# A change to a kernel

A Trainium2 kernel in raw Bass. Each change is traced through the code before it is run; then its result is given, and at the end why.

## The inputs

From the reference program:

~~~python
kernel_name = 'mk_xattn_seq_d2_seqx_r4_954af4'
~~~

The reference program's inputs, by name, type and shape:

~~~text
x: float32 [16, 256, 512]
ctx_2048: float32 [16, 256, 512]
mask_1x1xSxS2_fc1: float32 [1, 1, 256, 256]
mask_Bx1xSxS2_ff1: float32 [16, 1, 256, 256]
L0_xattn_ln1_s: float32 [512]
L0_xattn_ln1_b: float32 [512]
L0_xattn_w_qkv: float32 [512, 1536]
L0_xattn_b_qkv: float32 [1536]
L0_xattn_w_ao: float32 [512, 512]
L0_xattn_b_ao: float32 [512]
L0_xattn_ln2_s: float32 [512]
L0_xattn_ln2_b: float32 [512]
L0_xattn_w_q: float32 [512, 512]
L0_xattn_b_q: float32 [512]
L0_xattn_w_kv: float32 [512, 1024]
L0_xattn_b_kv: float32 [1024]
L0_xattn_w_co: float32 [512, 512]
L0_xattn_b_co: float32 [512]
L0_xattn_ln3_s: float32 [512]
L0_xattn_ln3_b: float32 [512]
L0_xattn_w1: float32 [512, 2048]
L0_xattn_b1: float32 [2048]
L0_xattn_w2: float32 [2048, 512]
L0_xattn_b2: float32 [512]
L1_xattn_ln1_w: float32 [512]
L1_xattn_ln1_b: float32 [512]
L1_xattn_ln2_w: float32 [512]
L1_xattn_ln2_b: float32 [512]
L1_xattn_maa_x: float32 [512]
L1_xattn_maa_w: float32 [512]
L1_xattn_maa_k: float32 [512]
L1_xattn_maa_v: float32 [512]
L1_xattn_maa_r: float32 [512]
L1_xattn_maa_g: float32 [512]
L1_xattn_maa_w1: float32 [512, 160]
L1_xattn_maa_w2: float32 [5, 32, 512]
L1_xattn_time_decay: float32 [512]
L1_xattn_decay_w1: float32 [512, 64]
L1_xattn_decay_w2: float32 [64, 512]
L1_xattn_faaaa: float32 [32, 16, 1]
L1_xattn_Wr: float32 [512, 512]
L1_xattn_Wk: float32 [512, 512]
L1_xattn_Wv: float32 [512, 512]
L1_xattn_Wg: float32 [512, 512]
L1_xattn_Wo: float32 [512, 512]
L1_xattn_gn_w: float32 [512]
L1_xattn_gn_b: float32 [512]
L1_xattn_fmaa_k: float32 [512]
L1_xattn_fmaa_r: float32 [512]
L1_xattn_fWk: float32 [512, 512]
L1_xattn_fWr: float32 [512, 512]
L1_xattn_fWv: float32 [512, 512]
~~~

## The kernel

This version passes the check below. Parts that the changes do not touch are left out, as marked.

~~~python
from contextlib import ExitStack
import concourse.bass as bass
import numpy as np
from concourse import mybir
F32 = mybir.dt.float32
F32R = mybir.dt.float32r
ALU = mybir.AluOpType
ACT = mybir.ActivationFunctionType
AX = mybir.AxisListType.X
P = 128
B, T, C = 16, 256, 512
KC = C // P
TC = T // P
# ... lines 14 to 17 left out
RH, RS = 32, 16
# ... lines 19 to 33 left out
class Units:
# ... lines 35 to 39 left out
        for name, _, reader in uses:
# ... lines 41 to 44 left out
    def emptied(self, it, name):
        per = self.per[self.reader(name)]
        return it * per + (per + self.order[name])
    def emptied_last(self, it, name):
        return it * self.per[self.reader(name)] + self.order[name]
    def reader(self, name):
# ... lines 51 to 53 left out
    def before(self, it, name):
        here = self.at[name]
        same = [u for u in self.uses if u[1] == self.unit(name)]
        k = same.index(self.uses[here])
        last = same[k - 1]
        per = self.per[last[2]]
        return last[2], it * per + (self.order[last[0]] + (per if k else 0))
def col(cols, name, c):
    return cols[:, COL_AT[name] + c:COL_AT[name] + c + 1]
def layernorm_stats(nc, x, stats, mv, ve):
    for tc in range(TC):
        nc.vector.bn_stats(stats[:, tc, :], x[:, tc, :])
    nc.vector.drain()
    for tc in range(TC):
        nc.vector.bn_aggr(mv[:, tc, :], stats[:, tc, :])
    nc.vector.drain()
    return nc.vector.tensor_scalar(ve[:, :], mv[:, :, 1], EPS, None, ALU.add)
def layernorm_apply(nc, x, mv, rstd, xhat):
    for tc in range(TC):
        last = nc.vector.tensor_scalar(xhat[:, tc, :], x[:, tc, :], mv[:, tc, 0:1], rstd[:, tc:tc + 1],
                                       ALU.subtract, ALU.mult)
    return last
def attention_phase(nc, d, w, dsem, cross):
# ... lines 77 to 79 left out
    LT = 3
    FILLS = {0: ["k2", "ctx2"], 1: ["q3"], 2: ["k3"], 4: ["ctx3"], 5: ["v0"],
             6: ["v1"] + (["encT0", "encT1"] if cross else []), 7: ["lnT0", "lnT1", "out0"], 8: ["out1", "ctx0"], 9: ["q0"],
             10: ["k0"], 11: ["q1"], 12: ["k1", "ctx1"], 15: ["q2"]}
    PART = {"attn": ("k2", "q3", "k3", "v0", "v1", "ctx0", "ctx1"), "lag": ("ctx2", "ctx3", "out0", "out1"),
            "front": ("encT0", "encT1", "lnT0", "lnT1", "q0", "k0", "q1", "k1", "q2")}
    PART_OF = {name: part for part, names in PART.items() for name in names}
    SHIFT = {"attn": 0, "lag": -1, "front": 1}
    units = Units([(name, i % 4, "act" if name in ("lnT0", "lnT1") else "dve")
                   for i, name in enumerate(name for n in range(NH) for name in FILLS.get(n, []))])
    with ExitStack() as ctx:
        def sb(name, *shape, dtype=F32):
            return ctx.enter_context(nc.sbuf_tensor(tag + name, list(shape), dtype))
        def split(name, *shape):
            return sb(name + "_high", *shape, dtype=F32R), sb(name + "_low", *shape, dtype=F32R)
        def sem(name):
            return ctx.enter_context(nc.semaphore(tag + name))
        x_in = sb("x_in", P, TC, C)
# ... lines 98 to 109 left out
        weights = {n: split("w_" + n, P, KC, C) for n in ("q", "k", "v", "o")}
# ... lines 111 to 121 left out
        mv = sb("mv", P, TC, 2)
# ... lines 123 to 128 left out
        row_loaded, x_loaded, xb_loaded = sem("row_loaded"), sem("x_loaded"), sem("xb_loaded")
        enc_loaded, mask_loaded, out_stored = sem("enc_loaded"), sem("mask_loaded"), sem("out_stored")
        mask_released = sem("mask_released")
        filled = sem("filled")
        emptied = {"act": sem("emptied_act"), "dve": sem("emptied_dve")}
        stats_ready, rstd_ready, xhat_ready = sem("stats_ready"), sem("rstd_ready"), sem("xhat_ready")
# ... lines 135 to 162 left out
        def iterations(engine, body):
            body(-1, ("front",))
            body(0, ("attn", "front"))
            with engine.Fori(1, B - 1) as k:
                body(k, ("attn", "lag", "front"))
            body(B - 1, ("attn", "lag"))
            body(B, ("lag",))
        with nc.Block() as block:
# ... lines 171 to 238 left out
            def _(pool):
# ... lines 240 to 242 left out
                def body(k, parts):
                    for n in range(NH):
                        if n == 1 and "lag" in parts:
                            pool.wait_ge(xb_loaded, 16 * k)
                            nc.gpsimd.tensor_tensor(xb[:, :, :], xb[:, :, :],
                                                    row_out[:, :].unsqueeze(1).to_broadcast([P, TC, C]),
                                                    ALU.add).then_inc(xb_ready, 1)
                        kk, h = behind(k, n, 1)
                        if ("lag" if n < 1 else "attn") in parts:
                            pool.wait_ge(rsum_ready, head(kk, h))
                            nc.gpsimd.tensor_tensor(prob[:, h % 4, :, :], prob[:, h % 4, :, :],
                                                    rsums[:, h, :].unsqueeze(2).to_broadcast([P, TC, T]),
                                                    ALU.mult).then_inc(prob_ready, 1)
                        if n == 5 and "front" in parts:
                            pool.wait_ge(stats_ready, k + 2)
                            nc.gpsimd.tensor_tensor(rstd[:, :], ve[:, :], w["neghalf"][:, :],
                                                    ALU.pow).then_inc(rstd_ready, 1)
                iterations(pool, body)
            @block.scalar
            def _(act):
# ... lines 263 to 294 left out
                def body(k, parts):
                    for n in range(NH):
                        if "attn" in parts:
                            act.wait_ge(t_ready, head(k, n))
                            for tc in range(TC):
                                op = nc.scalar.activation(prob[:, n % 4, tc, :], t[:, n % 2, tc, :], ACT.Exp,
                                                          bias=tmin[:, n, tc:tc + 1], scale=-1.0,
                                                          accum_out=psums[:, n, tc:tc + 1])
                            op.then_inc(exp_done, 1)
                        kk, h = behind(k, n, LT)
                        if ("lag" if n < LT else "attn") in parts:
                            act.wait_ge(pt_filled, head(kk, h))
                            g = h // HPC
                            if not first(kk) or g >= 2:
                                act.wait_ge(pv_done, kk * (NH // HPC) + (g - 1))
                            nc.scalar.copy(probT[:, h % (2 * HPC), :, :], ps_t[:, h % 2, :, :]).then_inc(pt_copied, 1)
                        for name in FILLS.get(n, []):
                            if name not in SPLIT and units.reader(name) == "dve":
                                continue
                            if PART_OF[name] in parts:
                                move(k, name)
                            else:
                                nc.scalar.drain()
                                act.sem_inc(high_ready if name in SPLIT else emptied["act"], 1)
                iterations(act, body)
            @block.vector
            def _(dve):
# ... lines 322 to 377 left out
                def body(k, parts):
                    if cross and "attn" in parts:
                        take_mask(k)
                    for n in range(NH):
# ... lines 382 to 394 left out
                        kk, h = behind(k, n, 1)
# ... lines 396 to 410 left out
            def _(pe):
# ... lines 412 to 419 left out
                def fill(k, name):
# ... lines 421 to 423 left out
                    if what in ("encT", "lnT"):
# ... lines 425 to 428 left out
                        src = x_in if what == "lnT" else enc
# ... lines 430 to 450 left out
                    else:
                        kk = k + SHIFT[PART_OF[name]]
# ... lines 453 to 466 left out
                def body(k, parts):
                    for n in range(NH):
                        if "attn" in parts:
                            m, g = n // HPC, n % HPC
                            if m % 2 == 0:
                                pe.wait_ge(stacked[g], 16 * 3 * (k * 2 + (m // 2 + 1)))
                            if not first(k) or n >= 2:
                                pe.wait_ge(s_read, head(k, n - 2))
                            for tc in range(TC):
                                op = nc.tensor.matmul(ps_s[:, n % 2, tc, :], stack[:, 0, g, m, tc * P:(tc + 1) * P],
                                                      stack[:, 1, g, m, :], start=True, stop=True)
                            op.then_inc(s_filled, 1)
                        kk, h = behind(k, n, LT)
                        if ("lag" if n < LT else "attn") in parts:
                            pe.wait_ge(prob_ready, head(kk, h))
                            if not first(kk) or h >= 2:
                                pe.wait_ge(pt_copied, head(kk, h - 2))
                            for kc in range(TC):
                                for tc in range(TC):
                                    op = nc.tensor.transpose(ps_t[:, h % 2, kc, tc * P:(tc + 1) * P],
                                                             prob[:, h % 4, tc, kc * P:(kc + 1) * P], w["ident"][:, :])
                            op.then_inc(pt_filled, 1)
                        for name in FILLS.get(n, []):
                            reader, value = units.before(k + 1, name)
                            pe.wait_ge(emptied[reader], value)
                            if PART_OF[name] in parts:
                                fill(k, name)
                            else:
                                nc.tensor.drain()
                                pe.sem_inc(filled, 1)
                iterations(pe, body)
def phase_b(nc, d, w, dsem):
    with ExitStack() as ctx:
        def sb(name, *shape):
            return ctx.enter_context(nc.sbuf_tensor("b_" + name, list(shape), F32))
        def sem(name):
            return ctx.enter_context(nc.semaphore("b_" + name))
        units = Units([("lnT0", 0, "act"), ("lnT1", 1, "act")] +
                      [(f"up{i}", (i + 2) % 6, "act") for i in range(FC // 2)] +
                      [("down0", 6, "dve"), ("down1", 7, "dve")])
        NU = FC // 2
        x_in = sb("x_in", P, TC, C)
        xb = sb("xb", P, TC, C)
        x4 = sb("x4", P, TC, C)
        xhat = sb("xhat", P, TC, C)
# ... lines 512 to 516 left out
        mv = sb("mv", P, TC, 2)
# ... lines 518 to 521 left out
        row_loaded, x_loaded, x4_stored = sem("row_loaded"), sem("x_loaded"), sem("x4_stored")
        filled = sem("filled")
        emptied = {"act": sem("emptied_act"), "dve": sem("emptied_dve")}
        stats_ready, rstd_ready, xhat_ready = sem("stats_ready"), sem("rstd_ready"), sem("xhat_ready")
# ... lines 526 to 529 left out
        with nc.Block() as block:
# ... lines 531 to 549 left out
            def _(pool):
                pool.wait_ge(row_loaded, 16)
                def inverse_deviation(k):
                    pool.wait_ge(stats_ready, k)
                    nc.gpsimd.tensor_tensor(rstd[:, :], ve[:, :], w["neghalf"][:, :], ALU.pow).then_inc(rstd_ready, 1)
# ... lines 555 to 634 left out
            def _(pe):
                def unit(it, name):
                    reader, value = units.before(it, name)
                    pe.wait_ge(emptied[reader], value)
                    return ps[:, units.unit(name), :]
                with pe.Fori(0, B) as it:
                    pe.wait_ge(xhat_ready, it + 1)
# ... lines 642 to 665 left out
                            op = nc.tensor.matmul(u, act2[:, m, tc * P:(tc + 1) * P], w["w2"][:, m, :],
                                                  start=(m == 0), stop=(m == FC - 1))
                        op.then_inc(filled, 1)
# ... lines 669 to 678 stand in the diff
    units = Units([(name, i % 2, reader) for i, (name, reader) in enumerate(order)])
    STEP_OF = {name: n for n in FILLS for name, _ in FILLS[n]}
    with ExitStack() as ctx:
        def sb(name, *shape, dtype=F32):
            return ctx.enter_context(nc.sbuf_tensor("c_" + name, list(shape), dtype))
        def sem(name):
            return ctx.enter_context(nc.semaphore("c_" + name))
        state1 = sb("state1", P, KC)
        xaT = sb("xaT", P, KC, T + 1)
        sx = sb("sx", P, KC, T)
        xmix = sb("xmix", P, 2, KC, T)
        x_in = xmix[:, 0, :, :].rearrange("p (t a) n -> p t (a n)", t=TC)
# ... lines 691 to 694 left out
        vh, vl = sb("vh", P, 2, KC, T, dtype=F32R), sb("vl", P, 2, KC, T, dtype=F32R)
        bonusT = sb("bonusT", P, 2, KC, T)
        g2T = sb("g2T", P, 2, KC, T)
        s0 = sb("s0", P, 2, KC, RS)
        S = sb("S", P, 2, KC, T)
        zh, zl = sb("zh", P, 2, KC, T, dtype=F32R), sb("zl", P, 2, KC, T, dtype=F32R)
        ba, bb, bc = sb("ba", P, KC, T), sb("bb", P, KC, T), sb("bc", P, KC, T)
# ... lines 702 to 709 stand in the diff
        norm = {n: (sb(n + "_stats", P, TC, 6), sb(n + "_mv", P, TC, 2), sb(n + "_ve", P, TC), sb(n + "_rstd", P, TC))
                for n in ("ln1", "ln2")}
        NG = TC * RH
        gmean, gvar, grstd, gtmp = sb("gmean", P, NG), sb("gvar", P, NG), sb("grstd", P, NG), sb("gtmp", P, NG)
        spread, gather = sb("spread", P, RS, P, dtype=F32R), sb("gather", P, P + RS - 1, dtype=F32R)
        w = {**w, **{n: sb(n, P, KC, C) for n in LATE_C}}
        acc = ctx.enter_context(nc.psum_tensor("c_acc", [P, KC, T], F32))
        vb = ctx.enter_context(nc.psum_tensor("c_vb", [P, KC, T], F32))
        ps = ctx.enter_context(nc.psum_tensor("c_ps", [P, 2, KC * T], F32))
        spread_loaded, spread_ready = sem("spread_loaded"), sem("spread_ready")
        late_loaded, zeros_ready = sem("late_loaded"), sem("zeros_ready")
        x_loaded, x5_loaded, s0_loaded, out_stored = sem("x_loaded"), sem("x5_loaded"), sem("s0_loaded"), sem("out_stored")
        filled = sem("filled")
        emptied = {"act": sem("emptied_act"), "dve": sem("emptied_dve")}
        stats_ready = {n: sem(n + "_stats_ready") for n in norm}
        rstd_ready = {n: sem(n + "_rstd_ready") for n in norm}
        xhat_ready = {n: sem(n + "_xhat_ready") for n in norm}
        shift_ready, xj_ready, ruk_ready, vh_ready = sem("shift_ready"), sem("xj_ready"), sem("ruk_ready"), sem("vh_ready")
# ... lines 728 to 730 left out
        summed, acc_read = sem("summed"), sem("acc_read")
        yc_ready, sq_ready, gvar_ready, gdev_ready, zn_ready = (
            sem("yc_ready"), sem("sq_ready"), sem("gvar_ready"), sem("gdev_ready"), sem("zn_ready"))
# ... lines 734 to 736 left out
        def channels(name):
            return ps[:, units.unit(name), :].rearrange("p (c n) -> p c n", c=KC)
# ... lines 739 to 743 left out
            return [x[:, 2 * i:2 * i + 2, :].rearrange("p c n -> p (c n)") for i in range(2)]
        def step(k, n):
            return k * RS + (n + 1)
# ... lines 747 to 757 stand in the diff
            @block.sync
            def _(sp):
                sp.sem_inc(out_stored, 16)
                def load_front(s):
                    sp.dma_start(x_in[:, :, :], x_d[s]).then_inc(x_loaded, 16)
                    sp.dma_start(state1[:, :], d["state_cols"][s][:, 1, :]).then_inc(x_loaded, 16)
                def load_s0(s, par):
                    sp.dma_start(s0[:, par, :, :], d["s0"][s]).then_inc(s0_loaded, 16)
                load_front(0)
                load_s0(0, 0)
                sp.dma_start(xcT[:, 0, 0:P + RS - 1], d["gather"]).then_inc(spread_loaded, 16)
# ... lines 769 to 772 left out
                def body(k, parts, par):
                    if "back" in parts:
                        sp.wait_ge(out_stored, 16 * k)
                        sp.dma_start(x5[:, :, :], x_d[k - 1]).then_inc(x5_loaded, 16)
                        sp.dma_start(state0[:, :], d["state_cols"][k - 1][:, 0, :]).then_inc(x5_loaded, 16)
# ... lines 778 to 798 stand in the diff
                nc.gpsimd.memset(tT[:, :, :], 0.0)
                nc.gpsimd.memset(wT[:, :, :, 0:1], 0.0).then_inc(zeros_ready, 1)
                def inverse_deviation(name, count):
                    _, _, ve, rstd = norm[name]
# ... lines 803 to 812 stand in the diff
                                                    ALU.mult).then_inc(z_ready, 1)
                        if "front" in parts:
                            for i, name in enumerate(MIX):
                                if STEP_OF["m" + name] == n:
                                    pool.wait_ge(emptied["dve"], units.emptied(k + 1, "m" + name))
                                    xj = xmix[:, (i + 1) % 2, :, :]
                                    nc.gpsimd.tensor_tensor(xj, xj, xaT[:, :, 1:T + 1], ALU.add).then_inc(xj_ready, 1)
                        if n == STEP_OF["o"] and "back" in parts:
                            inverse_deviation("ln2", k)
                iterations(pool, body)
            @block.scalar
            def _(act):
                act.wait_ge(zeros_ready, 1)
                act.sem_inc(emptied["act"], units.per["act"])
# ... lines 827 to 829 left out
                nc.scalar.copy(gather[:, :], xcT[:, 0, 0:P + RS - 1]).then_inc(spread_ready, 1)
# ... lines 831 to 836 left out
                def move(k, name, par):
                    other = 1 - par
# ... lines 839 to 855 left out
                    elif name == "dec1":
                        act.wait_ge(filled, units.filled(k + 1, name))
                        nc.scalar.activation(decT[:, :], channels(name)[0:DD, 0, :], ACT.Tanh).then_inc(emptied["act"], 1)
                    elif name == "dec2":
                        if not (isinstance(k, int) and k < 1):
                            act.wait_ge(scanned, k * RS)
# ... lines 862 to 865 left out
                        nc.scalar.drain()
                        nc.scalar.activation(wT[:, other, :, 1:T], wT[:, other, :, 1:T], ACT.Exp,
                                             scale=-1.0).then_inc(emptied["act"], 1)
                    elif name == "k":
                        act.wait_ge(filled, units.filled(k + 1, name))
                        nc.scalar.copy(kT[:, other, :, :], channels(name)).then_inc(emptied["act"], 1)
                    elif name == "r":
                        if not (isinstance(k, int) and k < 1):
                            act.wait_ge(z_ready, k * RS)
                        act.wait_ge(filled, units.filled(k + 1, name))
                        nc.scalar.copy(rT[:, other, :, :], channels(name)).then_inc(emptied["act"], 1)
                    elif name == "bonus":
                        act.wait_ge(filled, units.filled(k + 1, name))
                        nc.scalar.copy(bonusT[:, other, :, :], channels(name)).then_inc(emptied["act"], 1)
# ... lines 880 to 888 stand in the diff
                            op = nc.scalar.activation(zT[:, c, :], channels(name)[:, c, :], ACT.Identity,
                                                      bias=col(w["cols"], "gn_b", c), scale=col(w["cols"], "gn_w", c))
                        op.then_inc(emptied["act"], 1)
                    elif name == "xcT":
                        act.wait_ge(x5_loaded, 32 * k)
                        act.wait_ge(filled, units.filled(k + 1, name))
                        shifted(name, xcT, state0, "rln2_w", "rln2_b").then_inc(emptied["act"], 1)
                    elif name == "kk":
                        act.wait_ge(filled, units.filled(k + 1, name))
                        nc.scalar.activation(kkT[:, :, :], channels(name), ACT.Relu).then_inc(emptied["act"], 1)
                        nc.scalar.drain()
                        nc.scalar.activation(kkT[:, :, :], kkT[:, :, :], ACT.Square).then_inc(kk_ready, 1)
# ... lines 901 to 903 left out
                def body(k, parts, par):
                    for n in range(STEPS):
                        if n < RS and "wkv" in parts:
                            if n == 0:
                                act.wait_ge(s0_loaded, 16 * k + 16)
                            if not first(k) or n >= 2:
                                act.wait_ge(zl_ready, step(k, n - 2))
                            nc.scalar.copy(S[:, n % 2, :, 0], s0[:, par, :, n]).then_inc(a0_ready, 1)
                        if 1 <= n <= RS and "wkv" in parts:
                            act.wait_ge(z_ready, step(k, n - 1))
# ... lines 914 to 919 stand in the diff
                        for name, reader in FILLS.get(n, []):
                            if PART_OF.get(name, "front") in parts:
                                move(k, name, par)
                            elif reader == "act":
                                nc.scalar.drain()
                                act.sem_inc(emptied["act"], 1)
                iterations(act, body)
            @block.vector
            def _(dve):
                dve.sem_inc(emptied["dve"], units.per["dve"])
                dve.sem_inc(g_used, 1)
# ... lines 931 to 934 left out
                def shift(src, dst, mixes):
                    nc.vector.tensor_tensor(dst[:, :, :], src[:, :, 0:T], src[:, :, 1:T + 1], ALU.subtract)
                    nc.vector.drain()
                    for x, mix, ready in mixes:
                        for c in range(KC):
                            op = nc.vector.scalar_tensor_tensor(x[:, c, :], dst[:, c, :], col(w["cols"], mix, c),
                                                                src[:, c, 1:T + 1], ALU.mult, ALU.add)
                        op.then_inc(ready, 1)
                def mix(k, name):
                    dve.wait_ge(filled, units.filled(k + 1, "m" + name))
                    for c in range(KC):
                        op = nc.vector.scalar_tensor_tensor(xmix[:, (MIX.index(name) + 1) % 2, c, :],
                                                            channels("m" + name)[:, c, :],
# ... lines 948 to 958 stand in the diff
                    if n == STEP_OF["r"]:
                        dve.wait_ge(emptied["act"], units.emptied(k + 1, "r"))
                        for c in range(KC):
                            op = nc.vector.scalar_tensor_tensor(bonusT[:, other, c, :], rT[:, other, c, :],
# ... lines 963 to 976 stand in the diff
                        dve.wait_ge(filled, units.filled(k + 1, "y"))
                        nc.vector.reduce_sum(gmean[:, :], groups(tokens("y")), axis=AX)
                        nc.vector.drain()
                        nc.vector.tensor_scalar(gmean[:, :], gmean[:, :], 1.0 / RS, None, ALU.mult)
                        nc.vector.drain()
                        nc.vector.tensor_tensor(groups(by_token(yc)), groups(tokens("y")), over_group(gmean),
                                                ALU.subtract)
                        nc.vector.drain()
                        dve.sem_inc(emptied["dve"], 1)
                        dve.sem_inc(yc_ready, 1)
                    if n == 1:
                        dve.wait_ge(sq_ready, k)
                        nc.vector.reduce_sum(gvar[:, :], groups(by_token(sq)), axis=AX)
                        nc.vector.drain()
                        nc.vector.tensor_scalar(gvar[:, :], gvar[:, :], 1.0 / RS, EPS, ALU.mult,
                                                ALU.add).then_inc(gvar_ready, 1)
                    if n == 3:
                        dve.wait_ge(gdev_ready, k)
                        nc.vector.reciprocal(grstd[:, :], grstd[:, :])
                        nc.vector.drain()
                        nc.vector.tensor_tensor(gtmp[:, :], grstd[:, :], grstd[:, :], ALU.mult)
                        nc.vector.drain()
                        nc.vector.tensor_tensor(gtmp[:, :], gtmp[:, :], gvar[:, :], ALU.mult)
                        nc.vector.drain()
                        nc.vector.tensor_scalar(gtmp[:, :], gtmp[:, :], -0.5, 1.5, ALU.mult, ALU.add)
                        nc.vector.drain()
                        nc.vector.tensor_tensor(grstd[:, :], grstd[:, :], gtmp[:, :], ALU.mult)
                        nc.vector.drain()
                        nc.vector.tensor_tensor(groups(by_token(yc)), groups(by_token(yc)), over_group(grstd),
                                                ALU.mult).then_inc(zn_ready, 1)
                    if n == STEP_OF["zT"]:
                        dve.wait_ge(emptied["act"], units.emptied(k + 1, "zT"))
                        nc.vector.tensor_tensor(zT[:, :, :], zT[:, :, :], g2T[:, other, :, :], ALU.mult).then_inc(g_used, 1)
                    if n == STEP_OF["o"]:
                        dve.wait_ge(x5_loaded, 32 * k)
                        dve.wait_ge(filled, units.filled(k + 1, "o"))
                        nc.vector.scalar_tensor_tensor(x5[:, :, :], tokens("o"), 0.5, x5[:, :, :], ALU.mult,
                                                       ALU.add).then_inc(emptied["dve"], 1)
                        nc.vector.drain()
                        layernorm_stats(nc, x5, *ln2[:3]).then_inc(stats_ready["ln2"], 1)
                    if n == STEP_OF["o"] + 1:
                        dve.wait_ge(rstd_ready["ln2"], k)
                        layernorm_apply(nc, x5, ln2[1], ln2[3], by_token(xhat)).then_inc(xhat_ready["ln2"], 1)
                    if n == STEP_OF["xcT"]:
                        dve.wait_ge(emptied["act"], units.emptied(k + 1, "xcT"))
                        shift(xcT, sxc, [(xk2, "fmaa_k", shift2_ready), (xr2, "fmaa_r", shift2_ready)])
                    if n == STEP_OF["kv"]:
                        dve.wait_ge(emptied["act"], units.emptied(k + 1, "rr"))
                        dve.wait_ge(filled, units.filled(k + 1, "kv"))
                        nc.vector.scalar_tensor_tensor(by_token(gated), by_token(rrt), 1.0, tokens("kv"), ALU.add,
                                                       ALU.mult).then_inc(emptied["dve"], 1)
# ... lines 1028 to 1049 stand in the diff
                                dve.wait_ge(zl_ready, step(k, n - 2))
                            nc.vector.tensor_tensor(S[:, n % 2, :, 1:T], kT[:, par, :, 0:T - 1], vb[:, :, 0:T - 1],
                                                    ALU.mult).then_inc(a_ready, 1)
                            nc.vector.drain()
                            dve.wait_ge(a0_ready, step(k, n))
                            nc.vector.tensor_tensor_scan(flat(S[:, n % 2, :, :]), flat(wT[:, par, :, :]),
                                                         flat(S[:, n % 2, :, :]), 0.0, ALU.mult,
                                                         ALU.add).then_inc(scanned, 1)
                        if 1 <= n <= RS and "wkv" in parts:
                            dve.wait_ge(zh_ready, step(k, n - 1))
# ... lines 1060 to 1066 stand in the diff
                        if "front" in parts:
                            front(k, n, other)
                        if "back" in parts:
                            back(k, n, other)
                        for name, reader in FILLS.get(n, []):
                            if reader == "dve" and PART_OF.get(name, "front") not in parts:
                                nc.vector.drain()
                                dve.sem_inc(emptied["dve"], 1)
                iterations(dve, body)
            @block.tensor
            def _(pe):
                pe.wait_ge(dsem["c"], 16 * len(WEIGHTS_C))
                pe.wait_ge(zeros_ready, 1)
                def to_channel_layout(name, src):
                    for c in range(KC):
                        for tc in range(TC):
# ... lines 1083 to 1108 stand in the diff
                    elif name == "t":
                        pe.wait_ge(shift_ready, k + 2)
                        for n0, n in ((0, P), (P, DM)):
                            for c in range(KC):
                                op = nc.tensor.matmul(u[0:n, n0 // P, :], w["maa_w1"][:, c, n0:n0 + n],
                                                      xmix[:, 0, c, :], start=(c == 0), stop=(c == KC - 1))
# ... lines 1115 to 1121 left out
                    elif name == "dec1":
                        pe.wait_ge(xj_ready, NMIX * k + (NMIX + 1))
                        for c in range(KC):
                            op = nc.tensor.matmul(u[0:DD, 0, :], w["decay_w1"][:, c, :], xmix[:, 1, c, :],
                                                  start=(c == 0), stop=(c == KC - 1))
                    elif name == "dec2":
                        pe.wait_ge(emptied["act"], units.emptied(k + 1, "dec1"))
                        for c in range(KC):
# ... lines 1130 to 1140 stand in the diff
                            op = nc.tensor.matmul(to, w["same_head"][:, :], src, start=True, stop=True)
                    elif name == "y":
                        pe.wait_ge(acc_read, k)
                        for tc in range(TC):
                            for c in range(KC):
                                op = nc.tensor.transpose(tokens(name)[:, tc, c * P:(c + 1) * P],
                                                         yT[:, c, tc * P:(tc + 1) * P], w["ident"][:, :])
                    elif name == "zT":
                        pe.wait_ge(zn_ready, k)
                        op = to_channel_layout(name, by_token(yc))
# ... lines 1151 to 1170 stand in the diff
                            if n == 0:
                                pe.wait_ge(spread_ready, 2)
                                pe.wait_ge(emptied["dve"], units.emptied_last(k + 1, "v"))
                            if not first(k) or n >= 1:
                                pe.wait_ge(a_ready, step(k, n - 1))
                            for to, high, low in zip(halves(vb), halves(vh[:, par, :, :]), halves(vl[:, par, :, :])):
                                nc.tensor.matmul(to, spread[:, n, :], high, start=True, stop=False)
                                op = nc.tensor.matmul(to, spread[:, n, :], low, start=False, stop=True)
                            op.then_inc(vb_filled, 1)
                        j = n - 2
                        if j >= 0 and "wkv" in parts:
                            pe.wait_ge(zl_ready, step(k, j))
                            if j == 0 and not first(k):
                                pe.wait_ge(acc_read, k)
                            pick = gather[:, RS - 1 - j:RS - 1 - j + P]
                            for to, high, low in zip(halves(acc), halves(zh[:, j % 2, :, :]), halves(zl[:, j % 2, :, :])):
                                nc.tensor.matmul(to, pick, high, start=(j == 0), stop=False)
# ... lines 1188 to 1200 stand in the diff
             "Wo": (KC, C), "fWk": (KC, C)}
LATE_C = ("fWr", "fWv")
def build_program(nc, d, out):
    with ExitStack() as ctx:
        def sb(name, *shape):
            return ctx.enter_context(nc.sbuf_tensor("w_" + name, list(shape), F32))
# ... lines 1207 to 1269 left out
~~~

## The check

Each version is built for the chip and then run in the instruction-level simulator with its race detector on. The run must end, and the outputs must be finite and agree with the reference within bounds. A version can fail by a data race, a semaphore race, a deadlock, NaN or inf, wrong values, a read of memory that it has not written, or a refusal by the build. The simulator fills memory that was never written with NaN and refuses most reads of bytes that still belong to an earlier tile. The race detector takes semaphore waits and drains, with what follows from them, as order. Queue order serves between TensorE's matmuls and transposes, except in the row-tile case below; on another engine it does not order a compute instruction's write after an earlier compute instruction's read, whatever the distance. It also counts as data races, when nothing orders them, two engines on one PSUM bank and 32-partition quadrant, reads included; two matmuls from different row tiles of one tiling mode into one bank and quadrant; and two Pool instructions in which different Q7 cores both read or both write the same 16 partitions, the cores being counted from each operand's start partition. A wait on an engine's compute instruction covers its earlier compute instructions. Most reads of SBUF or PSUM bytes last written under another tensor's name are refused, padding included.

## Change 1, to the kernel above

~~~diff
--- before.py
+++ after.py
@@ -669,10 +669,11 @@
 def phase_c(nc, d, out, w, dsem):
     STEPS = RS + 2
     MIX = ("w", "k", "r", "v", "g")
-    FILLS = {0: [("g", "dve"), ("y", "dve")], 1: [("xaT", "act")], 2: [("t", "act")], 3: [("mw", "dve"), ("mk", "dve")],
-             4: [("dec1", "act")], 5: [("dec2", "act"), ("zT", "act")], 6: [("k", "act")], 7: [("mr", "dve"), ("o", "dve")],
-             9: [("r", "act"), ("xcT", "act")], 10: [("mv", "dve"), ("kk", "act")], 11: [("bonus", "act")],
-             12: [("v", "dve")], 13: [("mg", "dve"), ("rr", "act")], 15: [("kv", "dve")]}
+    FILLS = {0: [("y", "dve"), ("xaT", "act")], 1: [("g", "dve")], 2: [("t", "act")], 3: [("mw", "dve"), ("mk", "dve")],
+             4: [("dec1", "act"), ("zT", "act")], 5: [("dec2", "act")], 6: [("o", "dve")], 8: [("k", "act"), ("mr", "dve")],
+             9: [("xcT", "act")], 10: [("r", "act"), ("mv", "dve")], 11: [("bonus", "act")], 12: [("kk", "act")],
+             14: [("v", "dve"), ("mg", "dve")], 16: [("rr", "act")], 17: [("kv", "dve")]}
+    BEGUN = {0: "g", 5: "o", 7: "k", 9: "r", 11: "kk", 13: "v", 15: "rr"}
     PART_OF = {"g": "wkv", "y": "back", "zT": "back", "o": "back", "xcT": "back", "kk": "back", "rr": "back",
                "kv": "back"}
     order = [f for n in range(STEPS) for f in FILLS.get(n, [])]
@@ -702,8 +703,8 @@
         x5 = sb("x5", P, TC, C)
         state0 = sb("state0", P, KC)
         xcT = sb("xcT", P, KC, T + 1)
-        yT, sxc, gated = ba, ba, ba
-        yc, xhat, xk2, kkT = bb, bb, bb, bb
+        yT, sxc = ba, ba
+        yc, xhat, xk2, kkT, gated = bb, bb, bb, bb, bb
         sq, zT, xr2, rrt = bc, bc, bc, bc
         def by_token(x):
             return x[:, :, :].rearrange("p (t a) n -> p t (a n)", t=TC)
@@ -747,11 +748,13 @@
         def first(k):
             return isinstance(k, int) and k == 0
         def iterations(engine, body):
-            body(-1, ("front",), 1)
-            body(0, ("wkv", "front"), 0)
-            with engine.Fori(1, B - 1, 2) as k:
-                body(k, ("wkv", "back", "front"), 1)
-                body(k + 1, ("wkv", "back", "front"), 0)
+            body(-1, ("front", "norm"), 1)
+            body(0, ("wkv", "front", "norm"), 0)
+            with engine.Fori(1, B - 3, 2) as k:
+                body(k, ("wkv", "back", "front", "norm"), 1)
+                body(k + 1, ("wkv", "back", "front", "norm"), 0)
+            body(B - 3, ("wkv", "back", "front", "norm"), 1)
+            body(B - 2, ("wkv", "back", "front"), 0)
             body(B - 1, ("wkv", "back"), 1)
             body(B, ("back",), 0)
         with nc.Block() as block:
@@ -778,21 +781,13 @@
                     if "front" in parts and not (isinstance(k, int) and k < 0):
                         sp.wait_ge(a0_ready, step(k, 0))
                         load_s0(k + 1, 1 - par)
-                    if not (isinstance(k, int) and k >= B - 2):
+                    if "norm" in parts:
                         sp.wait_ge(filled, units.filled(k + 1, "v"))
                         load_front(k + 2)
                     if "back" in parts:
                         sp.wait_ge(out_ready, k)
                         sp.dma_start(out_d[k - 1], x5[:, :, :]).then_inc(out_stored, 16)
-                body(-1, ("front",), 1)
-                body(0, ("wkv", "front"), 0)
-                with sp.Fori(1, B - 3, 2) as k:
-                    body(k, ("wkv", "back", "front"), 1)
-                    body(k + 1, ("wkv", "back", "front"), 0)
-                body(B - 3, ("wkv", "back", "front"), 1)
-                body(B - 2, ("wkv", "back", "front"), 0)
-                body(B - 1, ("wkv", "back"), 1)
-                body(B, ("back",), 0)
+                iterations(sp, body)
                 sp.wait_ge(out_stored, (B + 1) * 16)
             @block.gpsimd
             def _(pool):
@@ -803,10 +798,11 @@
                     pool.wait_ge(stats_ready[name], count)
                     nc.gpsimd.tensor_tensor(rstd[:, :], ve[:, :], w["neghalf"][:, 0:TC],
                                             ALU.pow).then_inc(rstd_ready[name], 1)
+                inverse_deviation("ln1", 1)
                 def body(k, parts, par):
                     for n in range(STEPS):
-                        if n == 0 and "front" in parts:
-                            inverse_deviation("ln1", k + 2)
+                        if n == RS and "norm" in parts:
+                            inverse_deviation("ln1", k + 3)
                         if n < RS and "wkv" in parts:
                             pool.wait_ge(scanned, step(k, n))
                             nc.gpsimd.tensor_tensor(S[:, n % 2, :, :], S[:, n % 2, :, :], rT[:, par, :, :],
@@ -880,9 +876,6 @@
                     elif name == "v":
                         act.wait_ge(filled, units.filled(k + 1, name))
                         nc.scalar.copy(vh[:, other, :, :], channels(name)).then_inc(vh_ready, 1)
-                    elif name == "y":
-                        act.wait_ge(yc_ready, k)
-                        nc.scalar.activation(sq[:, :, :], yc[:, :, :], ACT.Square).then_inc(sq_ready, 1)
                     elif name == "zT":
                         act.wait_ge(filled, units.filled(k + 1, name))
                         for c in range(KC):
@@ -914,6 +907,9 @@
                             if not first(k) or n >= 3:
                                 act.wait_ge(summed, step(k, n - 3))
                             nc.scalar.copy(zh[:, (n - 1) % 2, :, :], S[:, (n - 1) % 2, :, :]).then_inc(zh_ready, 1)
+                        if n == 1 and "back" in parts:
+                            act.wait_ge(yc_ready, k)
+                            nc.scalar.activation(sq[:, :, :], yc[:, :, :], ACT.Square).then_inc(sq_ready, 1)
                         if n == 2 and "back" in parts:
                             act.wait_ge(gvar_ready, k)
                             nc.scalar.activation(grstd[:, :], gvar[:, :], ACT.Sqrt).then_inc(gdev_ready, 1)
@@ -948,11 +944,19 @@
                                                             col(w["cols"], "maa_" + name, c), sx[:, c, :], ALU.add, ALU.mult)
                     op.then_inc(emptied["dve"], 1)
                 def front(k, n, other):
-                    if n == 1:
+                    if n == 0:
                         dve.wait_ge(emptied["act"], units.emptied(k + 1, "xaT"))
                         if not (isinstance(k, int) and k < 0):
                             dve.wait_ge(filled, units.filled(k, "v"))
                         shift(xaT, sx, [(xmix[:, 0, :, :], "maa_x", shift_ready)])
+                    if n == STEP_OF["v"]:
+                        dve.wait_ge(vh_ready, k + 2)
+                        dve.wait_ge(emptied["act"], units.emptied(k + 1, "bonus"))
+                        nc.vector.tensor_tensor(vl[:, other, :, :], channels("v"), vh[:, other, :, :], ALU.subtract)
+                        nc.vector.tensor_tensor(bonusT[:, other, :, :], channels("v"), bonusT[:, other, :, :],
+                                                ALU.mult)
+                        nc.vector.drain()
+                        dve.sem_inc(emptied["dve"], 1)
                     for name in MIX:
                         if n == STEP_OF["m" + name]:
                             mix(k, name)
@@ -963,14 +967,6 @@
                                                                 col(w["cols"], "faaaa", c), kT[:, other, c, :],
                                                                 ALU.mult, ALU.mult)
                         op.then_inc(ruk_ready, 1)
-                    if n == STEP_OF["v"]:
-                        dve.wait_ge(vh_ready, k + 2)
-                        dve.wait_ge(emptied["act"], units.emptied(k + 1, "bonus"))
-                        nc.vector.tensor_tensor(vl[:, other, :, :], channels("v"), vh[:, other, :, :], ALU.subtract)
-                        nc.vector.tensor_tensor(bonusT[:, other, :, :], channels("v"), bonusT[:, other, :, :],
-                                                ALU.mult)
-                        nc.vector.drain()
-                        dve.sem_inc(emptied["dve"], 1)
                 def back(k, n, other):
                     ln2 = norm["ln2"]
                     if n == 0:
@@ -1028,22 +1024,18 @@
                         nc.vector.drain()
                         nc.vector.scalar_tensor_tensor(x5[:, :, :], by_token(gated), 0.5, x5[:, :, :], ALU.mult,
                                                        ALU.add).then_inc(out_ready, 1)
+                def layernorm_begin(s):
+                    nc.vector.drain()
+                    dve.wait_ge(x_loaded, 32 * s + 32)
+                    layernorm_stats(nc, x_in, *norm["ln1"][:3]).then_inc(stats_ready["ln1"], 1)
+                def layernorm_end(s):
+                    dve.wait_ge(rstd_ready["ln1"], s + 1)
+                    layernorm_apply(nc, x_in, norm["ln1"][1], norm["ln1"][3], x_in).then_inc(xhat_ready["ln1"], 1)
+                layernorm_begin(0)
+                layernorm_end(0)
                 def body(k, parts, par):
                     other = 1 - par
-                    ln1 = norm["ln1"]
                     for n in range(STEPS):
-                        if n == 0 and "back" in parts:
-                            nc.vector.drain()
-                            dve.wait_ge(summed, k * RS)
-                            nc.vector.tensor_tensor(yT[:, :, :], acc[:, :, :], bonusT[:, other, :, :],
-                                                    ALU.add).then_inc(acc_read, 1)
-                        if n == 0 and "front" in parts:
-                            nc.vector.drain()
-                            dve.wait_ge(x_loaded, 32 * k + 64)
-                            layernorm_stats(nc, x_in, *ln1[:3]).then_inc(stats_ready["ln1"], 1)
-                        if n == 1 and "front" in parts:
-                            dve.wait_ge(rstd_ready["ln1"], k + 2)
-                            layernorm_apply(nc, x_in, ln1[1], ln1[3], x_in).then_inc(xhat_ready["ln1"], 1)
                         if n < RS and "wkv" in parts:
                             dve.wait_ge(vb_filled, step(k, n))
                             if not first(k) or n >= 2:
@@ -1060,7 +1052,16 @@
                             half = (n - 1) % 2
                             nc.vector.tensor_tensor(zl[:, half, :, :], S[:, half, :, :], zh[:, half, :, :],
                                                     ALU.subtract).then_inc(zl_ready, 1)
-                        if n == 0 and "wkv" in parts:
+                        if n == RS and "norm" in parts:
+                            layernorm_begin(k + 2)
+                        if n == RS + 1 and "norm" in parts:
+                            layernorm_end(k + 2)
+                        if n == RS + 1 and "wkv" in parts:
+                            nc.vector.drain()
+                            dve.wait_ge(summed, k * RS + RS)
+                            nc.vector.tensor_tensor(yT[:, :, :], acc[:, :, :], bonusT[:, par, :, :],
+                                                    ALU.add).then_inc(acc_read, 1)
+                        if n == STEP_OF["g"] and "wkv" in parts:
                             dve.wait_ge(th_ready, k + 1)
                             nc.vector.scalar_tensor_tensor(g2T[:, par, :, :], g2T[:, par, :, :], 1.0, channels("g"),
                                                            ALU.add, ALU.mult).then_inc(emptied["dve"], 1)
@@ -1083,26 +1084,28 @@
                             op = nc.tensor.transpose(channels(name)[:, c, tc * P:(tc + 1) * P],
                                                      src[:, tc, c * P:(c + 1) * P], w["ident"][:, :])
                     return op
-                def project(name, weights, src):
-                    for m in range(KC):
+                def part_of(count, half):
+                    return range(half * (count // 2), (half + 1) * (count // 2))
+                def project(name, weights, src, half):
+                    for m in part_of(KC, half):
                         for c in range(KC):
                             op = nc.tensor.matmul(channels(name)[:, m, :], weights[:, c, m * P:(m + 1) * P],
                                                   src[:, c, :], start=(c == 0), stop=(c == KC - 1))
                     return op
-                def project_to_tokens(name, src, weights):
-                    for tc in range(TC):
+                def project_to_tokens(name, src, weights, half):
+                    for tc in part_of(TC, half):
                         for c in range(KC):
                             op = nc.tensor.matmul(tokens(name)[:, tc, :], src[:, c, tc * P:(tc + 1) * P],
                                                   weights[:, c, :], start=(c == 0), stop=(c == KC - 1))
                     return op
-                def mixed(k, i, name):
+                def mixed(k, i, name, half):
                     pe.wait_ge(xj_ready, NMIX * k + (NMIX + i + 1))
-                    return project(name, w["W" + name], xmix[:, (i + 1) % 2, :, :])
-                def fill(k, name, other):
+                    return project(name, w["W" + name], xmix[:, (i + 1) % 2, :, :], half)
+                def fill(k, name, other, half):
                     u = channels(name)
                     if name == "g":
                         pe.wait_ge(xj_ready, NMIX * k + NMIX)
-                        op = project(name, w["Wg"], xmix[:, 1, :, :])
+                        op = project(name, w["Wg"], xmix[:, 1, :, :], half)
                     elif name == "xaT":
                         pe.wait_ge(xhat_ready["ln1"], k + 2)
                         op = to_channel_layout(name, x_in)
@@ -1130,11 +1133,11 @@
                             op = nc.tensor.matmul(u[:, c, :], w["decay_w2"][0:DD, c * P:(c + 1) * P], decT[:, :],
                                                   start=True, stop=True)
                     elif name == "k":
-                        op = mixed(k, 1, name)
+                        op = mixed(k, 1, name, half)
                     elif name == "r":
-                        op = mixed(k, 2, name)
+                        op = mixed(k, 2, name, half)
                     elif name == "v":
-                        op = mixed(k, 3, name)
+                        op = mixed(k, 3, name, half)
                     elif name == "bonus":
                         pe.wait_ge(ruk_ready, k + 2)
                         for to, src in zip(halves(u), halves(bonusT[:, other, :, :])):
@@ -1151,20 +1154,22 @@
                     elif name == "o":
                         pe.wait_ge(late_loaded, 16 * len(LATE_C))
                         pe.wait_ge(g_used, k + 1)
-                        op = project_to_tokens(name, zT, w["Wo"])
+                        op = project_to_tokens(name, zT, w["Wo"], half)
                     elif name == "xcT":
                         pe.wait_ge(xhat_ready["ln2"], k)
                         op = to_channel_layout(name, by_token(xhat))
                     elif name == "kk":
                         pe.wait_ge(shift2_ready, 2 * k - 1)
-                        op = project(name, w["fWk"], xk2)
+                        op = project(name, w["fWk"], xk2, half)
                     elif name == "rr":
                         pe.wait_ge(shift2_ready, 2 * k)
-                        op = project_to_tokens(name, xr2, w["fWr"])
+                        op = project_to_tokens(name, xr2, w["fWr"], half)
                     else:
                         pe.wait_ge(kk_ready, k)
-                        op = project_to_tokens(name, kkT, w["fWv"])
-                    op.then_inc(filled, 1)
+                        project_to_tokens(name, kkT, w["fWv"], 0)
+                        op = project_to_tokens(name, kkT, w["fWv"], 1)
+                    if half:
+                        op.then_inc(filled, 1)
                 def body(k, parts, par):
                     for n in range(STEPS):
                         if n < RS and "wkv" in parts:
@@ -1188,13 +1193,20 @@
                                 op = nc.tensor.matmul(to, pick, low, start=False, stop=(j == RS - 1))
                             op.then_inc(summed, 1)
                         for name, _ in FILLS.get(n, []):
+                            if name not in BEGUN.values():
+                                reader, value = units.before(k + 1, name)
+                                pe.wait_ge(emptied[reader], value)
+                            if PART_OF.get(name, "front") in parts:
+                                fill(k, name, 1 - par, 1)
+                            else:
+                                nc.tensor.drain()
+                                pe.sem_inc(filled, 1)
+                        if n in BEGUN:
+                            name = BEGUN[n]
                             reader, value = units.before(k + 1, name)
                             pe.wait_ge(emptied[reader], value)
                             if PART_OF.get(name, "front") in parts:
-                                fill(k, name, 1 - par)
-                            else:
-                                nc.tensor.drain()
-                                pe.sem_inc(filled, 1)
+                                fill(k, name, 1 - par, 0)
                 iterations(pe, body)
 WEIGHTS_C = {"Wk": (KC, C), "Wv": (KC, C), "Wr": (KC, C), "Wg": (KC, C), "maa_w1": (KC, NMIX * DM),
              "maa_w2": (2, C), "decay_w1": (KC, DD), "decay_w2": (C,), "same_head": (P,),
~~~

### Trace

1. Hunks in order.
- `FILLS` is re-timed and `BEGUN` added: the order of units on the two `ps` slots changes.
- `gated` moves from `ba` to `bb`.
- `iterations` gains the part "norm" and peels bodies B-3 and B-2. Sync now uses it, loading `x_in` and `state1` under "norm".
- Pool: one `inverse_deviation("ln1", 1)` before the bodies, then one at step RS.
- ACT: `sq` leaves `move` for step 1.
- DVE: `shift` at step 0, the v block ahead of the mixes, layernorm at steps 16/17, `yT` at step 17, g at `STEP_OF["g"]`.
- PE: fills split in halves; only the second half increments `filled`.

2. Slots. The order is y0 xaT1 g0 t1 mw0 mk1 dec1-0 zT1 dec2-0 o1 k0 mr1 xcT0 r1 mv0 bonus1 kk0 v1 mg0 rr1 kv0: 21 units, 10 DVE and 11 ACT. Does any unit land between the two halves of a begun unit on its slot? g begins after xaT in step 0 and ends in step 1; o spans 5 to 6, k 7 to 8, r 9 to 10, kk 11 to 12, v 13 to 14, rr 15 to 16. Each second half stands first in its `FILLS` entry, and no other fill lies between the halves. The `before` wait is issued once, at the beginning. Clear.

3. Banks. `channels` has 256 fp32 per m, so two m fill 2 KiB. `project` half 0 is m 0,1 in one bank and half 1 is m 2,3 in the next. `project_to_tokens` takes one 512-column bank per tc. The Trainium skill's PSUM page says a start clears bits over one whole bank; here groups run one after another in a bank, and a finished group is not accumulated again. `kv` runs both halves at once. `if half: op.then_inc(filled, 1)` keeps one increment per unit, and an increment on the later matmul covers the earlier half.

4. Counts of `emptied`. DVE must go y, g, mw, mk, o, mr, mv, v, mg, kv. In step 14 `v` now stands before the mix of `mg`, which matches. y is emptied in step 0, g in step 1, including the substitute increments at the end of a step. ACT order is xaT, t, dec1, zT, dec2, k, xcT, r, bonus, kk, rr, following the list. The increment for rr would stand in lines 901 to 903, which are left out.

5. Trips. With B = 16, `Fori(1, 13, 2)` gives pairs 1,2 to 11,12, then 13, 14, 15, 16 with par 1, 0, 1, 0. "norm" is in bodies -1 to 13, loading sequences 1 to 15; sequence 0 is loaded first. `layernorm_begin(0)` waits 32 and makes stats 1; Pool waits 1; `layernorm_end(0)` waits rstd 1 and makes xhat 1, what xaT of body -1 needs (`k + 2`). Body 5 begins sequence 7: x_loaded 256, stats 8, Pool waits `k + 3` = 8, DVE waits `s + 1` = 8, xhat 8; body 6 needs 8. Body 13 makes 16, which body 14 needs. Balanced.

6. `x_in` is `xmix[:, 0]`. Could the load hit live data? v is the last user of half 0 (`(3 + 1) % 2`), and Sync waits `filled` of v. g uses half 1, so its halves in the next body's steps 0 and 1 are untouched. Half 1 is rewritten by mw only after `filled` for mw, later than g. `state1` was read by ACT for xaT, upstream of v through shift and the mixes. The in-place apply follows drains inside `layernorm_stats`; the next write of half 0 waits emptied xaT, which follows PE's read.

7. `xaT` previously came after g in `filled`, so it followed Pool's last add `xj, xaT`. Now xaT is filled before g. Does ACT overwrite `xaT` while Pool still reads it for mg at step 14? In body k >= 0 ACT at step 16 waits `z_ready` for `step(k, 15)`; that Pool multiply comes at step 15, after the mg add, and a wait on an engine's compute instruction covers its earlier compute instructions. Body -1 has no z. There Pool's step 16 `inverse_deviation("ln1", 2)` follows mg's add, feeds `layernorm_end(1)`, then `xhat_ready`, PE's xaT and `filled`, on which a reader of the transposes must wait. ACT's own xaT wait is in left-out lines; the unit protocol is otherwise untouched. Ordered in both cases.

8. `sx` and DVE. Shift at step 0 rewrites `sx`, last read by mg at step 14. `layernorm_begin` or the `yT` block drains between them. Body 14 lacks norm, but body 15 has no front either.

9. `ba`. `yT` is written at step 17 and `sxc` at step 9. A drain precedes `yT`, PE finished its old `yT` read before DVE's step 0 wait on y, and the next `sxc` write follows y. `acc` waits `summed` 16k+16, given by PE's j = 15 before kv at step 17. `acc_read` becomes k+1, matching y's wait and j = 0's wait in the next body. `bonusT[par]` is the half filled by the preceding body as `other`; its next write is in the following body, past drains.

10. `bb`. Does the new `gated` overwrite `kkT` under PE? The DVE op waits `filled` of kv, so both halves have been read. The x5 sum reads `gated` after a drain; the next `yc` write follows another drain, after the reduction. `bc`: `sq` waits `yc_ready`, past DVE's read of `rrt`. zT is written after PE's zT transposes, which wait `zn_ready`; xr2 comes after o has read zT; rrt after both halves of rr.

11. Cycles, step by step. Step 0: PE does y and xaT, then g's half waits emptied y. DVE's shift needs only xaT, then it does y, so it closes. Step 1: ACT `sq` needs DVE's step 0; DVE `gvar` needs `sq`; g's tanh follows `sq` and DVE's g block follows it. Step 4 zT needs `zn_ready` from DVE step 3; o at 5 needs `g_used` from step 4. mr at 8 needs o emptied at 6; r at 9 needs mr and Pool at 8; kk at 11 needs mv at 10; v at 13 needs bonus at 11; rr at 15 needs v at 14; mg at 14 needs kk at 12; kv at 17 needs mg and `kk_ready`. Every dependence points to an earlier or the same step in a consistent order.

12. Steps 16 and 17. DVE's `x_loaded` wait needs Sync's load, which needs only v of step 14 and, in Sync's queue, last body's output store before that. `out_ready` is waited on after `load_front`. Pool's step 16 wait needs DVE's step 16, which needs Pool no later than z(15). No circle.

13. Legality: Pool handles SBUF only, operand shapes are unchanged, and no buffer grows.

14. The riskiest access is ACT's write of `xaT` ahead of g, closed by `act.wait_ge(z_ready, step(k, n - 1))` at n = 16 and by the norm chain in body -1. No printed line leaves a fault, so the forecast is a pass, with a residue for the left-out ACT and PE lines.

Verdict before the run: it passes the check (chance of passing: 84 in 100).

### Result

The version passed the check.

## Why change 1 passed

A near version failed with a data race:

~~~text
PsumBankConflict: PSUM bank conflict (core 0): PE WRITE(c_ps) and the earlier Activation READ(c_ps) both use PSUM bank 6, partitions 0-31, and nothing orders them: the earlier instruction is Activation instruction #2994 and engine PE is only synchronized with Activation instructions through #2993.
Prior Instruction I-7636 : ACT TensorCopy wait:S[c_filled]>=R[Activation_tmp_7633] out=[dt.float32r@c_vh_set:[[2048, 128], [1, 1024]]] in=[dt.float32@c_ps_set+1024:[[2048, 128], [1, 1024]]]  update:S[c_vh_ready]++1
[cut]
~~~

From that version to this one:

~~~diff
--- before.py
+++ after.py
@@ -950,4 +950,12 @@
                             dve.wait_ge(filled, units.filled(k, "v"))
                         shift(xaT, sx, [(xmix[:, 0, :, :], "maa_x", shift_ready)])
+                    if n == STEP_OF["v"]:
+                        dve.wait_ge(vh_ready, k + 2)
+                        dve.wait_ge(emptied["act"], units.emptied(k + 1, "bonus"))
+                        nc.vector.tensor_tensor(vl[:, other, :, :], channels("v"), vh[:, other, :, :], ALU.subtract)
+                        nc.vector.tensor_tensor(bonusT[:, other, :, :], channels("v"), bonusT[:, other, :, :],
+                                                ALU.mult)
+                        nc.vector.drain()
+                        dve.sem_inc(emptied["dve"], 1)
                     for name in MIX:
                         if n == STEP_OF["m" + name]:
@@ -960,12 +968,4 @@
                                                                 ALU.mult, ALU.mult)
                         op.then_inc(ruk_ready, 1)
-                    if n == STEP_OF["v"]:
-                        dve.wait_ge(vh_ready, k + 2)
-                        dve.wait_ge(emptied["act"], units.emptied(k + 1, "bonus"))
-                        nc.vector.tensor_tensor(vl[:, other, :, :], channels("v"), vh[:, other, :, :], ALU.subtract)
-                        nc.vector.tensor_tensor(bonusT[:, other, :, :], channels("v"), bonusT[:, other, :, :],
-                                                ALU.mult)
-                        nc.vector.drain()
-                        dve.sem_inc(emptied["dve"], 1)
                 def back(k, n, other):
                     ln2 = norm["ln2"]
~~~

The fragile place is step 14, whose entry is `14: [("v", "dve"), ("mg", "dve")]`. PE frees a slot by a count of `emptied["dve"]`, not by name. In `order` the DVE units run y, g, mw, mk, o, mr, mv, v, mg, kv, so v is the eighth increment of a round and mg the ninth. The next user of v's slot 1 is rr, begun at step 15; `units.before` makes PE wait for that eighth increment.

Here `if n == STEP_OF["v"]:` stands ahead of `for name in MIX:`. The eighth increment therefore follows `dve.wait_ge(vh_ready, k + 2)`, hence ACT's copy of v, and DVE's own reads with a drain.

The near version ran the mg mix first. Its increment became the eighth, and it waits only for mg's fill, not `vh_ready`. PE could then start rr while ACT still read v. The message shows this: the ACT copy into `c_vh` reads `c_ps` at +1024, slot 1, and PE is synchronized only through #2993 while that read is #2994. The PE write is not named; it is likely rr's first half.

The deciding rule comes from the code: DVE must increment in `order`. The message and the Trainium skill's PSUM page both make two engines on one bank and quadrant a conflict.

On a chip. No chip run of this version is shown, and a pass in the simulator leaves that open.

The trace in hindsight. The forecast was right. Step 4 decided it: "`v` now stands before the mix of `mg`, which matches". It did not follow a swapped count to rr's bank, and step 14 named the `xaT` write as riskiest instead.

Step 11 is false in "DVE's shift needs only xaT": for k >= 0 it also has `dve.wait_ge(filled, units.filled(k, "v"))`, met in the preceding body. Step 12 is false in "needs only v of step 14": Sync also waits `sp.wait_ge(a0_ready, step(k, 0))` before the load, met at step 0. Neither changes the outcome.

Parts of steps 4, 7 and 11 rested on left-out lines: rr's increment, ACT's `xaT` wait and g's tanh. The pass settles these for the check.

To carry over. When units that share a counting semaphore are moved into the same step, check that the consuming engine increments in the unit list's order. Otherwise a wait for one unit's slot can be met by another unit's increment.
